# A change to a kernel

A Trainium2 kernel in raw Bass. Each change is traced through the code before it is run; then its result is given, and at the end why.

## The inputs

From the reference program:

~~~python
kernel_name = 'mk_lm_tower_d1_tok_ids512_r4_3669be'
~~~

The reference program's inputs, by name, type and shape:

~~~text
x: int32 [8, 512]
L0_tok_emb_weight: float32 [125, 128]
L0_tok_conv_weight: float32 [128, 1, 2]
L0_attn_init_states: float32 [4, 64]
L0_attn_A: float32 [64, 64]
L0_attn_B: float32 [128, 256]
L0_attn_C: float32 [256, 128]
L0_attn_D: float32 [128, 128]
L0_ffn_ln_g: float32 [128]
L0_ffn_ln_b: float32 [128]
L0_ffn_attn_w: float32 [128, 128]
L0_ffn_attn_b: float32 [128]
L0_ffn_gate_w: float32 [8, 128]
L0_ffn_fc1_w: float32 [8, 512, 128]
L0_ffn_fc1_b: float32 [8, 512]
L0_ffn_fc2_w: float32 [8, 128, 512]
L0_ffn_fc2_b: float32 [8, 128]
L0_ffn_next_w: float32 [128, 128]
L0_ffn_next_b: float32 [128]
~~~

## The kernel

This version passes the check below. Parts that the changes do not touch are left out, as marked.

~~~python
from contextlib import ExitStack
import concourse.bass as bass
import numpy as np
from concourse import mybir
ALU = mybir.AluOpType
ACT = mybir.ActivationFunctionType
AX = mybir.AxisListType
F32 = mybir.dt.float32
BF16 = mybir.dt.bfloat16
F32R = mybir.dt.float32r
I32 = mybir.dt.int32
P = 128
NB = 8
L = 512
T = 16
NCH = L // T
NG = 2
GB = NB // NG
VOC = 125
NH, DH = 4, 64
NP = NH * DH // P
CH = 128
NE, HID = 8, 512
HC = HID // P
TQ = P // NCH
NQ = T // TQ
EXT = T + 1
HALF = L // 2
QMAX = 127.0
EPS = 1e-5
ROUND = 12582912.0
E2 = float(np.exp(np.float32(2.0)))
NS = 2
LEVELS = NCH.bit_length() - 1
HID_SLOTS = 4
CORR_SLOTS = 4
DVE_ROUND = NB - 2
HT_SLOTS = 4
LAG = 4
PA_COLS = dict(a=P, at=P, b=NP * P, init=NP, ln_g=1, ln_b=1, attn_b=1, next_b=1,
               fc1_b=NE * HC, fc2_b=NE)
PC_COLS = dict(ident=P, iota=1)
PB_COLS = dict(nw=CH, c=NP * CH, d=CH, attn=CH)
def spans(cols):
    out, at = {}, 0
    for name, n in cols.items():
        out[name] = slice(at, at + n)
        at += n
    return out, at
PA, PA_N = spans(PA_COLS)
PB, PB_N = spans(PB_COLS)
PC, PC_N = spans(PC_COLS)
def build(nc, ids, rows, emb, conv, pack_a, pack_b, pack_c, sel, fc1, fc2, out):
    with ExitStack() as ctx:
        def sb(name, shape, dt=F32):
            return ctx.enter_context(nc.sbuf_tensor(name, shape, dt))
        def sem(name):
            return ctx.enter_context(nc.semaphore(name))
# ... lines 59 to 64 left out
        with ExitStack() as embedding:
            def sb_embedding(name, shape, dt=F32):
                return embedding.enter_context(nc.sbuf_tensor(name, shape, dt))
# ... lines 68 to 77 left out
        out_p = [out_hi, sb("out_lo", [P, NE, HC * CH], F32R)]
# ... lines 79 to 93 left out
        with ExitStack() as scan_only:
            def sb_scan(name, shape):
                return scan_only.enter_context(nc.sbuf_tensor(name, shape, F32))
# ... lines 97 to 100 left out
        gel = sb("gel", [P, 2, L])
        res = sb("res", [P, 2, L])
# ... lines 103 to 107 left out
        X = sb("X", [P, NG, NP * GB, T, NCH])
        corr = sb("corr", [P, CORR_SLOTS, NP * GB, NCH])
        E = sb("E", [P, NG, NP * GB, NCH])
# ... lines 111 to 118 left out
        with ExitStack() as early:
            def sb_early(name, shape, dt=F32):
                return early.enter_context(nc.sbuf_tensor(name, shape, dt))
# ... lines 122 to 132 left out
        hT = sb("hT", [P, HT_SLOTS, L])
        xa = sb("xa", [P, NQ * CH])
        xaT_p = [sb(f"xaT_p{s}", [P, 2, 2, HALF], F32R) for s in range(NS)]
        bank = [ctx.enter_context(nc.psum_tensor(f"bank{n}", [P, 512], F32)) for n in range(8)]
# ... lines 137 to 167 left out
        fc1_done, hid_ready, o_done, gel_ready = sem("fc1_done"), sem("hid_ready"), sem("o_done"), sem("gel_ready")
        hid_lo_dve = sem("hid_lo_dve")
        fc1_split, fused_lo_ready, xaT_lo_ready, hid_lo_ready = (
            sem("fc1_split"), sem("fused_lo_ready"), sem("xaT_lo_ready"), sem("hid_lo_ready"))
        res_ready = sem("res_ready")
        stored = [sem("stored0"), sem("stored1")]
        def powers(n0, n1):
            return pw[:, n0:n1 + 1, :].rearrange("p n m -> p (n m)")
        a1, a1t = pa[:, PA["a"]], pa[:, PA["at"]]
        prep = [
# ... lines 178 to 191 left out
        N_POW = len(prep)
        N_PREP = N_POW + 1
        PARTS = ((0, 0), (1, 0), (0, 1))
        def step_of(n):
            return pw[:, T, :] if n == 0 else pk[:, n, :]
        def ks_src(g, lv):
            return E[:, g, :, 0:NCH - 2 ** lv]
        def ks_dst(g, lv):
            return E[:, g, :, 2 ** lv:NCH]
        def ks_bank(g, lv):
            n = NP * GB * (NCH - 2 ** lv)
            return bank[(2, 6)[g]][:, 0:n].rearrange("p (a k) -> p a k", a=NP * GB)
        def x_step(g, i):
            return X[:, g, :, i, :]
        def expert(b, half):
            return (2 * b + half) % NE
        G0_STEPS = (0, 0, 0, 0, 0, 1, 2, 3, 4, 6)
        U_DVE = (2, 2, 2, 2, 2, 4, 4, 4)
        PREP_ROUND = ((1, 0), (1, 0), (1, 0), (1, 1), (1, 1), (1, 1), (1, 1), (1, 1), (1, 1), (1, 1))
        FUSE_STEPS = (6, 7, 8, 9, 12, 13, 14, 15)
        FUSED_FRONT = len(FUSE_STEPS) * NP // HC
        WITH_SECOND = 8
        PLAN = (
            ("step",), ("step",), ("step",), ("doubling", "fuse"), ("doubling", "fuse"), (), (), (),
            ("doubling", "fuse"), ("doubling", "fuse"), ("doubling",), (),
            ("second",), ("second",), ("second",), ("second",),
            ("second", "second"), ("second", "second"), ("second", "second"), ("second", "second"),
            ("second",), ("second",), ("second",), ("second",))
        def embed_round_steps(b):
            return range(sum(G0_STEPS[:b]), sum(G0_STEPS[:b + 1]))
        def prep_tasks(b, after):
            first = sum(map(sum, PREP_ROUND[:b])) + (PREP_ROUND[b][0] if after else 0)
            return range(first, first + PREP_ROUND[b][after])
        def numbered(plan):
            done, out = dict(step=LEVELS + WITH_SECOND, doubling=0, fuse=FUSED_FRONT, second=0), []
            for names in plan:
                place = []
                for name in names:
                    place.append((name, done[name]))
                    done[name] += 1
                out.append(place)
            assert done == dict(step=T, doubling=LEVELS, fuse=NE, second=T)
            return out
        plan = numbered(PLAN)
        def scan_work(j, n):
            return plan[8 * (j + 3) + n]
        P2_BANKS = ((4, 5, 0, 1), (6, 7))
        def fuse_bank(e):
            return bank[(0 if e < FUSED_FRONT else 4) + e % 2]
        def second_bank(g, i):
            return bank[P2_BANKS[g][i % len(P2_BANKS[g])]][:, 0:NP * GB * NCH]
        def out_bank(b):
            return bank[0 if b >= NB - 3 and (NB - 1 - b) % 2 == 0 else 7]
        def wait_low(engine, part):
            k = part - 8 * DVE_ROUND
            if k < 0:
                engine.wait_ge(hid_lo_ready, part + 1)
            elif k % 2 == 0:
                engine.wait_ge(hid_lo_ready, 8 * DVE_ROUND + k // 2 + 1)
            else:
                engine.wait_ge(hid_lo_dve, k // 2 + 1)
        with nc.Block() as block:
            @block.sync
            def _(sp):
                sp.dma_start(emb_w[:], emb).then_inc(ld_emb, 16)
                sp.dma_start(ids_i[:], ids).then_inc(ld_ids, 16)
                sp.dma_start(rowsel[:].rearrange("r j p -> r (j p)"), rows).then_inc(ld_ids, 16)
                sp.dma_start(pa[:], pack_a).then_inc(ld_pa, 16)
                sp.dma_start(pw[:, 1, :], pack_a[:, PA["a"]]).then_inc(ld_pa, 16)
                sp.dma_start(pb[:], pack_b).then_inc(ld_pb, 16)
                sp.dma_start(fc2_w[:].rearrange("p (e m) -> p e m", e=NE), fc2).then_inc(ld_fc2, 16)
                sp.dma_start(sel_f[:], sel).then_inc(ld_sel, 16)
                sp.dma_start(fc1_w[:], fc1).then_inc(ld_fc1, 16)
                for b in range(NB):
                    sp.wait_ge(res_ready, b + 1)
                    sp.dma_start(out[b], res[:, b % 2, :]).then_inc(stored[b % 2], 16)
                for s in range(2):
                    sp.wait_ge(stored[s], 16 * (NB // 2))
            @block.gpsimd
            def _(pool):
                nc.gpsimd.memset(ones1[:], 1.0).then_inc(pool_const, 1)
                nc.gpsimd.memset(neg_half[:], -0.5).then_inc(pool_const, 1)
                link = [0]
                def chained(ins):
                    link[0] += 1
                    ins.then_inc(pool_link, 1)
                    pool.wait_ge(pool_link, link[0])
                pool.wait_ge(pool_const, 2)
                pool.wait_ge(ld_pa, 32)
                for g in range(NG):
                    for a in range(NP):
                        nc.gpsimd.tensor_copy(E[:, g, a * GB:(a + 1) * GB, 0],
                                              pa[:, PA["init"]][:, a:a + 1].broadcast_to([P, GB])).then_inc(init_ready, 1)
                for b in range(NB):
                    pool.wait_ge(mv1_ready, b + 1)
                    r = rstd1[:, b, :]
                    chained(nc.gpsimd.tensor_scalar(tmp1[:, 0, :], mv1[:, b, :, 1], EPS, None, ALU.add))
                    chained(nc.gpsimd.tensor_tensor(r, tmp1[:, 0, :], neg_half[:, 0:NQ], ALU.pow))
                    chained(nc.gpsimd.tensor_tensor(tmp1[:, 1, :], mv1[:, b, :, 0], r, ALU.mult))
                    nc.gpsimd.tensor_scalar(shift1[:, b, :], tmp1[:, 1, :], -1.0, None, ALU.mult).then_inc(rstd1_ready, 1)
                pool.wait_ge(ld_sel, 16)
                nc.gpsimd.tensor_copy(sel_r[:], sel_f[:]).then_inc(sel_ready, 1)
                for e in range(NE):
                    if e == 0:
                        pool.wait_ge(ld_fc1, 16)
                    s = slice(e * HID, (e + 1) * HID)
                    chained(nc.gpsimd.tensor_copy(fc1_p[0][:, s], fc1_w[:, s]))
                    nc.gpsimd.tensor_tensor(fc1_p[1][:, s], fc1_w[:, s], fc1_p[0][:, s].bitcast(F32),
                                            ALU.subtract).then_inc(fc1_split, 1)
                for j in range(-3, NB):
                    for n in range(8):
                        if 0 <= j < DVE_ROUND or (j >= DVE_ROUND and n % 2 == 0):
                            m, (half, c) = 8 * j + n, divmod(n, HC)
                            pool.wait_ge(hid_ready, m + 1)
                            if j >= 1:
                                pool.wait_ge(o_done, 2 * (j - 1) + half + 1)
                            nc.gpsimd.tensor_tensor(hid_p[1][:, half, c, :], hid_f[:, m % HID_SLOTS, :],
                                                    hid_p[0][:, half, c, :].bitcast(F32),
                                                    ALU.subtract).then_inc(hid_lo_ready, 1)
                        if j < 0:
                            for what, i in scan_work(j, n):
                                if what == "doubling":
                                    pool.wait_ge(ks_copied, i + 1)
                                    nc.gpsimd.tensor_tensor(ks_dst(1, i), ks_dst(1, i), corr[:, i % 2, :, 2 ** i:NCH],
                                                            ALU.add).then_inc(ks_ready[1], 1)
                                if what == "second":
                                    pool.wait_ge(corr_ready, i + 1)
                                    nc.gpsimd.tensor_tensor(x_step(1, i), x_step(1, i), corr[:, i % CORR_SLOTS],
                                                            ALU.add).then_inc(x2_ready[1], 1)
                        b = j + 2
                        if n == 3 and 0 <= b < NB:
                            pool.wait_ge(v2_ready, b + 1)
                            nc.gpsimd.tensor_tensor(rstd2[:, b, :, :].rearrange("p s q -> p (s q)"),
                                                    sq[:, b % 2, :, :].rearrange("p s q -> p (s q)"), neg_half[:],
                                                    ALU.pow).then_inc(rstd2_ready, 1)
            @block.scalar
            def _(act):
                act.dma_start(conv_w[:], conv[0:1, :].broadcast_to([P, 2 * CH])).then_inc(ld_conv, 16)
                act.dma_start(pc[:], pack_c).then_inc(ld_pc, 16)
                act.wait_ge(pool_const, 1)
                nc.scalar.activation(warm[:], ones1[0:1, 0:1], ACT.Gelu)
                def copy_out_prep(t):
                    act.wait_ge(prep_done, t + 1)
                    src = bank[4 + t % 2]
                    if t < N_POW:
                        dst = prep[t][0]
                        nc.scalar.activation(dst, src[:, 0:dst.shape[1]], ACT.Copy).then_inc(prep_ready, 1)
                    else:
                        nc.scalar.activation(attn_m[:], src[:, P:P + CH], ACT.Copy)
                        nc.scalar.activation(attn_c[:], src[:, 0:1], ACT.Identity, bias=pa[:, PA["attn_b"]])
                        nc.scalar.activation(out_c[:], src[:, 1:1 + NE], ACT.Identity,
                                             bias=pa[:, PA["next_b"]]).then_inc(prep_ready, 1)
                def copy_fused(e):
                    act.wait_ge(fused_done, e + 1)
                    nc.scalar.activation(out_p[0][:, e, :], fuse_bank(e)[:], ACT.Copy).then_inc(fused_ready, 1)
                def copy_step(g, i):
                    for a in range(NP):
                        act.wait_ge(step_done[g], NP * i + a + 1)
                        src = bank[6 + a][:, 0:GB * NCH].rearrange("p (b k) -> p b k", k=NCH)
                        s = slice(a * GB, (a + 1) * GB)
                        nc.scalar.activation(X[:, g, s, i, :], src, ACT.Copy).then_inc(x_ready[g], 1)
                        if i == T - 1:
                            nc.scalar.activation(E[:, g, s, 1:NCH], src[:, :, 0:NCH - 1],
                                                 ACT.Copy).then_inc(ends_ready[g], 1)
                act.wait_ge(ld_pa, 32)
                for b in range(NB + 2):
                    if b < NB:
                        act.wait_ge(gat_done, b + 1)
                        if b == 0:
                            act.wait_ge(tab_ready, 1)
                        nc.scalar.activation(h[:, b, :], bank[2][:], ACT.Relu, scale=scale_h[:]).then_inc(h_ready, 1)
                    for t in prep_tasks(b, 0):
                        copy_out_prep(t)
                    if b >= 2:
                        act.wait_ge(u_t_done, b - 1)
                        nc.scalar.activation(uT[:, b - 2, :, :].rearrange("p i k -> p (i k)"), bank[3][:],
                                             ACT.Copy).then_inc(uT_ready, 1)
                    for t in prep_tasks(b, 1):
                        copy_out_prep(t)
                    if 1 <= b <= NB and U_DVE[b - 1] < NQ:
                        act.wait_ge(rstd1_ready, b)
                        if b == 1:
                            act.wait_ge(h_ready, 1)
                        if b >= 3:
                            act.wait_ge(u_t_done, b - 2)
                        for q in range(U_DVE[b - 1], NQ):
                            s = slice(q * CH, (q + 1) * CH)
                            last = nc.scalar.activation(u[:, (b - 1) % 2, s], h[:, b - 1, s], ACT.Identity,
                                                        scale=rstd1[:, b - 1, q:q + 1], bias=shift1[:, b - 1, q:q + 1])
                        last.then_inc(u_act_ready, 1)
                    for i in embed_round_steps(b):
                        copy_step(0, i)
                for t in range(sum(map(sum, PREP_ROUND)), N_PREP):
                    copy_out_prep(t)
                for lv in range(LEVELS):
                    copy_step(1, lv)
                for i in range(LEVELS, LEVELS + WITH_SECOND):
                    copy_step(1, i)
                def gelu_out(j):
                    act.wait_ge(o_done, 2 * j + 2)
                    if j >= 2:
                        act.wait_ge(res_ready, j - 1)
                    for half in range(2):
                        e = expert(j, half)
                        s = slice(half * HALF, (half + 1) * HALF)
                        last = nc.scalar.activation(gel[:, j % 2, s], out_bank(j)[:, s], ACT.Gelu,
                                                    bias=out_c[:, e:e + 1])
                    last.then_inc(gel_ready, 1)
                for j in range(-3, NB):
                    for n in range(8):
                        if j < 0:
                            for what, i in scan_work(j, n):
                                if what == "step":
                                    copy_step(1, i)
                                if what == "second":
                                    act.wait_ge(p2_done[1], i + 1)
                                    if i == 0:
                                        act.wait_ge(ks_ready[1], LEVELS)
                                    if i >= CORR_SLOTS:
                                        act.wait_ge(x2_ready[1], i + 1 - CORR_SLOTS)
                                    nc.scalar.activation(corr[:, i % CORR_SLOTS], second_bank(1, i).rearrange(
                                        "p (a k) -> p a k", k=NCH), ACT.Copy).then_inc(corr_ready, 1)
                                if what == "fuse":
                                    copy_fused(i)
                                if what == "doubling":
                                    act.wait_ge(ks_done[1], i + 1)
                                    if i >= 2:
                                        act.wait_ge(ks_ready[1], i - 1)
                                    nc.scalar.activation(corr[:, i % 2, :, 2 ** i:NCH], ks_bank(1, i),
                                                         ACT.Copy).then_inc(ks_copied, 1)
                        if n == LAG - 1 and j >= 1:
                            gelu_out(j - 1)
                        if j >= 0:
                            m, (half, c) = 8 * j + n, divmod(n, HC)
                            act.wait_ge(fc1_done, m + 1)
                            if m >= HID_SLOTS:
                                wait_low(act, m - HID_SLOTS)
                            if j >= 1:
                                act.wait_ge(o_done, 2 * (j - 1) + half + 1)
                            e = expert(j, half)
                            bias = pa[:, PA["fc1_b"]][:, e * HC + c:e * HC + c + 1]
                            src = bank[5 + n % 2][:, 0:HALF]
                            full = nc.scalar.activation(hid_f[:, m % HID_SLOTS, :], src, ACT.Gelu, bias=bias)
                            if j < DVE_ROUND:
                                nc.scalar.activation(hid_p[0][:, half, c, :], src, ACT.Gelu,
                                                     bias=bias).then_inc(hid_ready, 1)
                            else:
                                full.then_inc(full_ready, 1)
                        b = j + 3
                        if n == 2 and b < NB:
                            act.wait_ge(rt_done, b + 1)
                            if b >= 2:
                                act.wait_ge(R_done, 2 * (b - 1))
                            nc.scalar.activation(r_T[:, b % 2, :], bank_rt, ACT.Copy).then_inc(rT_ready, 1)
                        b = j + 1
                        if n == 2 and 0 <= b < NB:
                            act.wait_ge(xa_t_done, b + 1)
                            if b >= 2:
                                act.wait_ge(fc1_done, 8 * (b - 1))
                            nc.scalar.activation(
                                xaT_p[0][:, b % 2, :, :].rearrange("p s (i k) -> p s i k", i=T),
# ... lines 453 to 455 left out
                        if n == 4 and 0 <= b < NB:
                            act.wait_ge(h_t_done, b + 1)
                            if b >= HT_SLOTS:
                                act.wait_ge(res_ready, b + 1 - HT_SLOTS)
                            nc.scalar.activation(hT[:, b % HT_SLOTS, :], bank[4][:], ACT.Copy).then_inc(hT_ready, 1)
                gelu_out(NB - 1)
            @block.vector
            def _(dve):
                link = [0]
                def chained(ins):
                    link[0] += 1
                    ins.then_inc(dve_link, 1)
                    dve.wait_ge(dve_link, link[0])
# ... lines 469 to 478 left out
                chained(nc.vector.tensor_scalar(q_c[:], conv_w[:], inv_c[:], None, ALU.mult))
                nc.vector.tensor_scalar(q_c[:], q_c[:], ROUND, -ROUND, ALU.add, ALU.add).then_inc(q_c_ready, 1)
                dve.wait_ge(ld_ids, 32)
                nc.vector.tensor_scalar(ids_b[:], ids_i[:], -1.0, float(VOC - 1), ALU.max, ALU.min).then_inc(ids_ready, 1)
# ... lines 483 to 494 left out
                def one_hot(b):
                    for s in range(2):
                        n = 2 * b + s
                        dve.wait_ge(idb_done, n + 1)
                        if b >= 2:
                            dve.wait_ge(gat_done, b - 1)
                        w = EXT * NCH // 2
                        nc.vector.tensor_scalar(onehot[:, b % 2, s * w:(s + 1) * w], bank[n % 2][0:VOC, 0:w],
                                                pc[0:VOC, PC["iota"]], None, ALU.is_equal).then_inc(oh_ready, 1)
                def statistics(b, st, st_ready, mv, mv_ready):
                    for q in range(NQ):
                        last = nc.vector.bn_stats(st[:, b % 2, q, :], h[:, b, q * CH:(q + 1) * CH])
                    last.then_inc(st_ready, 1)
                    dve.wait_ge(st_ready, b + 1)
                    for q in range(NQ):
                        last = nc.vector.bn_aggr(mv[:, b, q, :], st[:, b % 2, q, :])
                    last.then_inc(mv_ready, 1)
# ... lines 512 to 534 left out
                dve.wait_ge(ld_pc, 16)
                nc.vector.tensor_scalar(centre[:], ident, -1.0 / CH, None, ALU.add).then_inc(centre_ready, 1)
                def ks_add(lv):
                    dve.wait_ge(ks_done[0], lv + 1)
                    nc.vector.tensor_tensor(ks_dst(0, lv), ks_dst(0, lv), ks_bank(0, lv), ALU.add).then_inc(ks_ready[0], 1)
                def p2_add(i):
                    dve.wait_ge(p2_done[0], i + 1)
                    src = second_bank(0, i).rearrange("p (a k) -> p a k", k=NCH)
                    nc.vector.tensor_tensor(x_step(0, i), x_step(0, i), src, ALU.add).then_inc(x2_ready[0], 1)
                def fused_lo(e):
                    dve.wait_ge(fused_ready, e + 1)
                    nc.vector.tensor_tensor(out_p[1][:, e, :], fuse_bank(e)[:], out_p[0][:, e, :].bitcast(F32),
                                            ALU.subtract).then_inc(fused_lo_ready, 1)
# ... lines 548 to 550 left out
                for e in range(FUSED_FRONT):
                    dve.wait_ge(fused_done, e + 1)
                    nc.vector.tensor_copy(out_p[0][:, e, :], fuse_bank(e)[:]).then_inc(fused_ready, 1)
                    fused_lo(e)
                for lv in range(LEVELS):
# ... lines 556 to 558 left out
                def scan_part(j, places):
                    for n in places:
                        for what, i in scan_work(j, n):
                            if what == "fuse":
                                fused_lo(i)
                def high_parts(j, places):
                    if DVE_ROUND <= j < NB:
                        for n in places:
                            half, c = divmod(n, HC)
                            m = 8 * j + n
                            dve.wait_ge(full_ready, m + 1 - 8 * DVE_ROUND)
                            dve.wait_ge(o_done, 2 * (j - 1) + half + 1)
                            nc.vector.tensor_copy(hid_p[0][:, half, c, :],
                                                  hid_f[:, m % HID_SLOTS, :]).then_inc(hid_ready, 1)
                            if n % 2 == 1:
                                dve.wait_ge(hid_ready, m + 1)
                                nc.vector.tensor_tensor(hid_p[1][:, half, c, :], hid_f[:, m % HID_SLOTS, :],
                                                        hid_p[0][:, half, c, :].bitcast(F32),
                                                        ALU.subtract).then_inc(hid_lo_dve, 1)
                for j in range(-3, NB + 1):
                    b = j + 1
                    if 0 <= b < NB:
# ... lines 581 to 584 left out
                        for q in range(NQ):
                            s = slice(q * CH, (q + 1) * CH)
                            last = nc.vector.scalar_tensor_tensor(
                                out=xa[:, s], in0=bank[4][:, s], scalar=rstd2[:, b, 1, q:q + 1],
                                in1=xp[:, s], op0=ALU.mult, op1=ALU.add)
                        last.then_inc(xa_ready, 1)
                    if j < 0:
# ... lines 592 to 597 left out
                                amax[:, b % 2, :, 2 * a:2 * a + 2],
                                bank[a][:].rearrange("p (q n d) -> p q n d", q=NQ, n=2), AX.X, ALU.max,
                                apply_absolute_value=True)
                        last.then_inc(amax_ready, 1)
                        dve.wait_ge(amax_ready, b + 1)
                        chained(nc.vector.reciprocal(rcp[:, b % 2, :],
                                                     amax[:, b % 2, :, :].rearrange("p q n -> p (q n)")))
                        if b >= 2:
                            dve.wait_ge(rt_done, b - 1)
                        hi = r_s[:, b % 2, 0, :]
                        chained(nc.vector.tensor_scalar(hi.bitcast(F32R), rcp[:, b % 2, :], E2, None, ALU.mult))
                        nc.vector.scalar_tensor_tensor(out=r_s[:, b % 2, 1, :], in0=rcp[:, b % 2, :], scalar=E2,
                                                       in1=hi, op0=ALU.mult, op1=ALU.subtract).then_inc(rs_ready, 1)
                    if j < 0:
                        scan_part(j, [1])
                    b = j + 1
                    if 0 <= b < NB:
                        dve.wait_ge(xaT_ready, b + 1)
                        if b >= 2:
                            dve.wait_ge(fc1_done, 8 * (b - 1))
                        for half in range(2):
                            view = "p (i k) -> p i k"
                            last = nc.vector.scalar_tensor_tensor(
                                out=xaT_p[1][:, b % 2, half, :].rearrange(view, i=T),
                                in0=bank[3][:].rearrange("p (i s k) -> p s i k", i=T, s=2)[:, half],
                                scalar=attn_c[:],
                                in1=xaT_p[0][:, b % 2, half, :].bitcast(F32).rearrange(view, i=T),
                                op0=ALU.add, op1=ALU.subtract)
                        last.then_inc(xaT_lo_ready, 1)
                    b = j + 2
                    if 0 <= b < NB:
                        dve.wait_ge(y_done, b + 1)
                        nc.vector.tensor_tensor(h[:, b, :], h[:, b, :], bank[2][:], ALU.add).then_inc(h2_ready, 1)
                        dve.wait_ge(h2_ready, b + 1)
                        statistics(b, st2, st2_ready, mv2, mv2_ready)
                        if b >= 2:
                            dve.wait_ge(rstd2_ready, b - 1)
                        dve.wait_ge(mv2_ready, b + 1)
                        v, t = mv2[:, b, :, 1], sq[:, b % 2]
                        nc.vector.tensor_scalar(t[:, 0, :], v, EPS, None, ALU.add)
                        nc.vector.tensor_scalar(t[:, 1, :], v, 1.0 + EPS, EPS * EPS, ALU.mult,
                                                ALU.add).then_inc(v2_ready, 1)
                    if j < 0:
                        scan_part(j, [2])
                    high_parts(j, range(0, 4))
                    b = j + 3
                    if b < NB:
                        g, bb = divmod(b, GB)
                        if b == 0:
                            dve.wait_ge(fc1_split, NE)
                        for a in range(NP):
                            dve.wait_ge(R_done, 2 * b + a + 1)
                            if b >= 2:
                                dve.wait_ge(y_done, b - 1)
                            nc.vector.tensor_tensor(xh[:, b % 2, a, :],
                                                    X[:, g, a * GB + bb, :, :].rearrange("p i k -> p (i k)"),
                                                    bank[a][:], ALU.mult).then_inc(xh_ready, 1)
                    if j < 0:
                        scan_part(j, [3, 4, 5])
                    high_parts(j, range(4, 6))
                    if j >= 1:
                        o = j - 1
                        dve.wait_ge(gel_ready, o + 1)
                        dve.wait_ge(hT_ready, o + 1)
                        if o >= 2:
                            dve.wait_ge(stored[o % 2], 16 * (o // 2))
                        view = "p (s i k) -> p s i k"
                        nc.vector.tensor_tensor(res[:, o % 2, :].rearrange(view, s=2, i=T),
                                                gel[:, o % 2, :].rearrange(view, s=2, i=T),
                                                hT[:, o % HT_SLOTS, :].rearrange("p (i s k) -> p s i k", s=2, i=T),
                                                ALU.add).then_inc(res_ready, 1)
                    b = j + 2
                    if 0 <= b < NB:
                        dve.wait_ge(rstd2_ready, b + 1)
                        for q in range(NQ):
                            s = slice(q * CH, (q + 1) * CH)
                            last = nc.vector.tensor_scalar(xp[:, s], h[:, b, s], mv2[:, b, q, 0:1],
                                                           rstd2[:, b, 0, q:q + 1], ALU.subtract, ALU.mult)
                        last.then_inc(xp_ready, 1)
                    if j < 0:
                        scan_part(j, [6, 7])
                    high_parts(j, range(6, 8))
            @block.tensor
            def _(pe):
                mm = nc.tensor.matmul
                def prepare(t):
                    if t >= 2:
                        pe.wait_ge(prep_ready, t - 1)
                    dst = bank[4 + t % 2]
                    if t < N_POW:
                        out_, lhs, rhs, need = prep[t]
                        if need > max(t - 1, 0):
                            pe.wait_ge(prep_ready, need)
                        last = mm(dst[:, 0:out_.shape[1]], lhs, rhs, start=True, stop=True)
                    else:
                        pe.wait_ge(ld_pb, 16)
                        mm(dst[:, 0:1], pb[:, PB["attn"]], pa[:, PA["ln_b"]], start=True, stop=True)
                        mm(dst[:, 1:1 + NE], pb[:, PB["nw"]], pa[:, PA["fc2_b"]], start=True, stop=True)
                        pe.wait_ge(centre_ready, 1)
                        pe.wait_ge(attn_g_ready, 1)
                        last = mm(dst[:, P:P + CH], centre[:], attn_g[:], start=True, stop=True)
                    last.then_inc(prep_done, 1)
                def fuse_piece(e, c):
# ... lines 701 to 713 left out
                def fuse(e):
                    for c in range(HC):
                        fuse_piece(e, c)
                def spread_ids(b):
                    for s in range(2):
                        n = 2 * b + s
                        if n >= 2:
                            pe.wait_ge(oh_ready, n - 1)
                        mm(bank[n % 2][:, 0:EXT * NCH // 2], rowsel[:, n, :], ids_b[:], start=True,
                           stop=True).then_inc(idb_done, 1)
                def gather(b):
                    pe.wait_ge(oh_ready, 2 * b + 2)
                    if b >= 1:
                        pe.wait_ge(h_ready, b)
                    for q in range(NQ):
                        for n, (tap, part) in enumerate([(0, 0), (0, 1), (1, 0), (1, 1)]):
                            at = (q * TQ + tap) * NCH
                            last = mm(bank[2][:, q * CH:(q + 1) * CH], onehot[:, b % 2, at:at + P], tab[:, part, tap, :],
                                      start=(n == 0), stop=(n == 3))
                    last.then_inc(gat_done, 1)
                def transpose_u(b):
                    pe.wait_ge(u_ready, b + 1)
                    pe.wait_ge(u_act_ready, sum(n < NQ for n in U_DVE[:b + 1]))
                    if b >= 1:
                        pe.wait_ge(uT_ready, b)
                    for q in range(NQ):
                        s = slice(q * CH, (q + 1) * CH)
                        last = nc.tensor.transpose(bank[3][:, s], u[:, b % 2, s], ident)
                    last.then_inc(u_t_done, 1)
                def scan_step(g, i):
                    if i == 0:
                        pe.wait_ge(uT_ready, GB * (g + 1))
                    w = GB * NCH
                    for a in range(NP):
                        if i >= 1:
                            pe.wait_ge(x_ready[g], NP * (i - 1) + a + 1)
                        elif g == 1:
                            pe.wait_ge(ends_ready[0], a + 1)
                        last = mm(bank[6 + a][:, 0:w], pa[:, PA["b"]][:, a * P:(a + 1) * P],
                                  uT[:, g * GB:(g + 1) * GB, i, :], start=True, stop=(i == 0))
                        if i >= 1:
                            last = mm(bank[6 + a][:, 0:w], a1, X[:, g, a * GB:(a + 1) * GB, i - 1, :],
                                      start=False, stop=True)
                        last.then_inc(step_done[g], 1)
                        if g == 0 and i in FUSE_STEPS:
                            fuse_piece(*divmod(FUSE_STEPS.index(i) * NP + a, HC))
                def ks_step(g, lv):
                    if lv == 0:
                        pe.wait_ge(init_ready, NG * NP)
                        pe.wait_ge(ends_ready[g], NP)
                        pe.wait_ge(prep_ready, N_POW)
                        pe.wait_ge(h_ready, NB)
                    else:
                        pe.wait_ge(ks_ready[g], lv)
                    mm(ks_bank(g, lv), step_of(lv), ks_src(g, lv), start=True, stop=True).then_inc(ks_done[g], 1)
                def second_pass(g, i):
                    if i == 0:
                        pe.wait_ge(ks_ready[g], LEVELS)
                        pe.wait_ge(prep_ready, N_PREP)
                        pe.wait_ge(fused_lo_ready, FUSED_FRONT)
                        pe.wait_ge(ends_ready[g], NP)
                    if i >= len(P2_BANKS[g]):
                        pe.wait_ge((x2_ready[0], corr_ready)[g], i + 1 - len(P2_BANKS[g]))
                    mm(second_bank(g, i), a1 if i == 0 else pw[:, i + 1, :],
                       E[:, g, :, :].rearrange("p a k -> p (a k)"), start=True, stop=True).then_inc(p2_done[g], 1)
                pe.wait_ge(ld_pc, 16)
# ... lines 780 to 782 left out
                pe.wait_ge(amax_row_ready, 1)
                mm(bank[7][:, 0:1], ones1[:], amax_row[:], start=True, stop=True).then_inc(amax_bc_done, 1)
                pe.wait_ge(ids_ready, 1)
                spread_ids(0)
                spread_ids(1)
                pe.wait_ge(ld_pa, 32)
                for b in range(NB + 2):
                    if b == 0:
                        pe.wait_ge(tab_ready, 1)
                    if b < NB:
                        gather(b)
                    if b + 2 < NB:
                        spread_ids(b + 2)
                    for t in prep_tasks(b, 0):
                        prepare(t)
                    if b >= 2:
                        transpose_u(b - 2)
                    for t in prep_tasks(b, 1):
                        prepare(t)
                    for i in embed_round_steps(b):
                        scan_step(0, i)
                for t in range(sum(map(sum, PREP_ROUND)), N_PREP):
                    prepare(t)
                for lv in range(LEVELS):
                    ks_step(0, lv)
                    scan_step(1, lv)
                for i in range(T):
                    second_pass(0, i)
                    if (i + 1) % (T // WITH_SECOND) == 0:
                        scan_step(1, LEVELS + i // (T // WITH_SECOND))
                def transpose_x(b):
                    g, bb = divmod(b, GB)
                    pe.wait_ge(x2_ready[g], T)
                    for a in range(NP):
                        if b >= 1:
                            pe.wait_ge(xh_ready, 2 * (b - 1) + a + 1)
                        for q in range(NQ):
                            last = nc.tensor.transpose(bank[a][:, q * P:(q + 1) * P],
                                                       X[:, g, a * GB + bb, q * TQ:(q + 1) * TQ, :].rearrange("p i k -> p (i k)"),
                                                       ident)
                        last.then_inc(xt_done, 1)
                def transpose_r(b):
                    pe.wait_ge(rs_ready, b + 1)
                    if b == 0:
                        pe.wait_ge(uT_ready, NB)
                    else:
                        pe.wait_ge(rT_ready, b)
                    if b >= 3:
                        pe.wait_ge(xaT_lo_ready, b - 2)
                    nc.tensor.transpose(bank_rt, r_s[:, b % 2, :, :].rearrange("p s n -> p (s n)"),
                                        ident).then_inc(rt_done, 1)
                def spread_r(b):
                    pe.wait_ge(rT_ready, b + 1)
                    pe.wait_ge(sel_ready, 1)
                    pe.wait_ge(amax_ready, b + 1)
                    for a in range(NP):
                        for q in range(NQ):
                            n = q * NP + a
                            last = mm(bank[a][:, q * P:(q + 1) * P], sel_r[:, n * P:(n + 1) * P], r_T[:, b % 2, :],
                                      start=True, stop=True)
                        last.then_inc(R_done, 1)
# ... lines 844 to 857 left out
                def transpose_h(b):
                    pe.wait_ge(h2_ready, b + 1)
                    if b == 0:
                        pe.wait_ge(fused_lo_ready, NE - 1)
                    else:
                        pe.wait_ge(xa_ready, b)
                    for q in range(NQ):
                        s = slice(q * CH, (q + 1) * CH)
                        last = nc.tensor.transpose(bank[4][:, s], h[:, b, s], ident)
                    last.then_inc(h_t_done, 1)
                def attn(b):
                    pe.wait_ge(hT_ready, b + 1)
                    for q in range(NQ):
                        s = slice(q * CH, (q + 1) * CH)
                        last = mm(bank[4][:, s], hT[:, b % HT_SLOTS, s], attn_m[:], start=True, stop=True)
                    last.then_inc(attn_done, 1)
                def transpose_xa(b):
                    pe.wait_ge(xa_ready, b + 1)
                    pe.wait_ge(rT_ready, min(b + 3, NB))
                    for q in range(NQ):
                        s = slice(q * CH, (q + 1) * CH)
                        last = nc.tensor.transpose(bank[3][:, s], xa[:, s], ident)
                    last.then_inc(xa_t_done, 1)
                def fc1_part(b, n):
                    half, c = divmod(n, HC)
                    e = expert(b, half)
                    if n == 0:
                        pe.wait_ge(xaT_ready, b + 1)
# ... lines 886 to 892 left out
                    elif before >= 0:
                        pe.wait_ge(hid_ready, before + 1)
                    for k, (w, m) in enumerate(PARTS):
                        if n == 0 and m == 1:
                            pe.wait_ge(xaT_lo_ready, b + 1)
                        last = mm(bank[5 + n % 2][:, 0:HALF], fc1_p[w][:, e * HID + c * P:e * HID + (c + 1) * P],
                                  xaT_p[m][:, b % 2, half, :], start=(k == 0), stop=(k == len(PARTS) - 1))
                    last.then_inc(fc1_done, 1)
                def out_part(part):
                    b, n = divmod(part, 8)
                    half, c = divmod(n, HC)
                    e = expert(b, half)
                    if n == 0:
                        if b == NB - 3:
                            pe.wait_ge(xh_ready, NP * NB)
                        if b >= NB - 3:
                            pe.wait_ge(gel_ready, b - 1)
                        elif b >= 1:
                            pe.wait_ge(gel_ready, b)
                    pe.wait_ge(hid_ready, part + 1)
                    for k, (w, m) in enumerate(PARTS):
                        if m == 1:
                            wait_low(pe, part)
                        last = mm(out_bank(b)[:, half * HALF:(half + 1) * HALF], out_p[w][:, e, c * CH:(c + 1) * CH],
                                  hid_p[m][:, half, c, :], start=(c == 0 and k == 0),
                                  stop=(c == HC - 1 and k == len(PARTS) - 1))
                    if c == HC - 1:
                        last.then_inc(o_done, 1)
                def fill(j, n):
                    if j < 0:
                        for what, i in scan_work(j, n):
                            if what == "fuse":
                                fuse(i)
                            else:
                                {"step": scan_step, "doubling": ks_step, "second": second_pass}[what](1, i)
                    else:
                        if n == LAG - 1 and j >= 1:
                            out_part(8 * j + n - LAG)
                        fc1_part(j, n)
                        if n != LAG - 1 and 8 * j + n >= LAG:
                            out_part(8 * j + n - LAG)
                for j in range(-3, NB):
# ... lines 935 to 964 left out
def kernel(x, L0_tok_emb_weight, L0_tok_conv_weight, L0_attn_init_states, L0_attn_A, L0_attn_B, L0_attn_C,
# ... lines 966 to 972 left out
    before = np.full((NB, 1, NCH), -1, ids.dtype)
    before[:, 0, 1:] = ids[:, T - 1, :-1]
    ids = np.concatenate([before, ids], 1).reshape(2 * NB, EXT * NCH // 2)
    def diag(a):
        out = np.zeros((P, P), a.dtype)
        out[:DH, :DH] = a
        out[DH:, DH:] = a
        return out
    A = f(L0_attn_A)
# ... lines 982 to 1003 left out
    args = {n: nc.dram_tensor(f"in_{n}", a.shape, mybir.dt.from_np(a.dtype), kind="ExternalInput").ap()
            for n, a in arrays.items()}
    out = nc.dram_tensor("out", (NB, P, L), F32, kind="ExternalOutput").ap()
# ... lines 1007 to 1011 left out
~~~

## The check

Each version is built for the chip and then run in the instruction-level simulator with its race detector on. The run must end, and the outputs must be finite and agree with the reference within bounds. A version can fail by a data race, a semaphore race, a deadlock, NaN or inf, wrong values, a read of memory that it has not written, or a refusal by the build. The simulator fills memory that was never written with NaN and refuses most reads of bytes that still belong to an earlier tile. The race detector takes semaphore waits and drains, with what follows from them, as order. Queue order serves between TensorE's matmuls and transposes, except in the row-tile case below; on another engine it does not order a compute instruction's write after an earlier compute instruction's read, whatever the distance. It also counts as data races, when nothing orders them, two engines on one PSUM bank and 32-partition quadrant, reads included; two matmuls from different row tiles of one tiling mode into one bank and quadrant; and two Pool instructions in which different Q7 cores both read or both write the same 16 partitions, the cores being counted from each operand's start partition. A wait on an engine's compute instruction covers its earlier compute instructions. Most reads of SBUF or PSUM bytes last written under another tensor's name are refused, padding included.

## Change 1, to the kernel above

~~~diff
--- before.py
+++ after.py
@@ -207,7 +207,7 @@
             return (2 * b + half) % NE
         G0_STEPS = (0, 0, 0, 0, 0, 1, 2, 3, 4, 6)
         U_DVE = (2, 2, 2, 2, 2, 4, 4, 4)
-        PREP_ROUND = ((1, 0), (1, 0), (1, 0), (1, 1), (1, 1), (1, 1), (1, 1), (1, 1), (1, 1), (1, 1))
+        PREP_ROUND = ((1, 0), (1, 0), (1, 0), (1, 1), (1, 1), (2, 1), (1, 1), (1, 1), (1, 1), (1, 1))
         FUSE_STEPS = (6, 7, 8, 9, 12, 13, 14, 15)
         FUSED_FRONT = len(FUSE_STEPS) * NP // HC
         WITH_SECOND = 8
@@ -219,6 +219,7 @@
             ("second",), ("second",), ("second",), ("second",))
         def embed_round_steps(b):
             return range(sum(G0_STEPS[:b]), sum(G0_STEPS[:b + 1]))
+        assert sum(map(sum, PREP_ROUND)) == N_PREP
         def prep_tasks(b, after):
             first = sum(map(sum, PREP_ROUND[:b])) + (PREP_ROUND[b][0] if after else 0)
             return range(first, first + PREP_ROUND[b][after])
@@ -262,11 +263,15 @@
                 sp.dma_start(fc2_w[:].rearrange("p (e m) -> p e m", e=NE), fc2).then_inc(ld_fc2, 16)
                 sp.dma_start(sel_f[:], sel).then_inc(ld_sel, 16)
                 sp.dma_start(fc1_w[:], fc1).then_inc(ld_fc1, 16)
-                for b in range(NB):
+                for b in range(NB - 1):
                     sp.wait_ge(res_ready, b + 1)
                     sp.dma_start(out[b], res[:, b % 2, :]).then_inc(stored[b % 2], 16)
-                for s in range(2):
-                    sp.wait_ge(stored[s], 16 * (NB // 2))
+                for half in range(2):
+                    b, s = NB - 1, slice(half * HALF, (half + 1) * HALF)
+                    sp.wait_ge(res_ready, NB + half)
+                    sp.dma_start(out[b][:, s], res[:, b % 2, s]).then_inc(stored[b % 2], 16)
+                sp.wait_ge(stored[0], 16 * (NB // 2))
+                sp.wait_ge(stored[1], 16 * (NB // 2 + 1))
             @block.gpsimd
             def _(pool):
                 nc.gpsimd.memset(ones1[:], 1.0).then_inc(pool_const, 1)
@@ -381,22 +386,25 @@
                         last.then_inc(u_act_ready, 1)
                     for i in embed_round_steps(b):
                         copy_step(0, i)
-                for t in range(sum(map(sum, PREP_ROUND)), N_PREP):
-                    copy_out_prep(t)
                 for lv in range(LEVELS):
                     copy_step(1, lv)
                 for i in range(LEVELS, LEVELS + WITH_SECOND):
                     copy_step(1, i)
                 def gelu_out(j):
-                    act.wait_ge(o_done, 2 * j + 2)
+                    last_batch = j == NB - 1
+                    if not last_batch:
+                        act.wait_ge(o_done, 2 * j + 2)
                     if j >= 2:
                         act.wait_ge(res_ready, j - 1)
                     for half in range(2):
+                        if last_batch:
+                            act.wait_ge(o_done, 2 * j + half + 1)
                         e = expert(j, half)
                         s = slice(half * HALF, (half + 1) * HALF)
                         last = nc.scalar.activation(gel[:, j % 2, s], out_bank(j)[:, s], ACT.Gelu,
                                                     bias=out_c[:, e:e + 1])
-                    last.then_inc(gel_ready, 1)
+                        if last_batch or half == 1:
+                            last.then_inc(gel_ready, 1)
                 for j in range(-3, NB):
                     for n in range(8):
                         if j < 0:
@@ -610,6 +618,7 @@
                                                        in1=hi, op0=ALU.mult, op1=ALU.subtract).then_inc(rs_ready, 1)
                     if j < 0:
                         scan_part(j, [1])
+                    high_parts(j, range(0, 2))
                     b = j + 1
                     if 0 <= b < NB:
                         dve.wait_ge(xaT_ready, b + 1)
@@ -639,7 +648,7 @@
                                                 ALU.add).then_inc(v2_ready, 1)
                     if j < 0:
                         scan_part(j, [2])
-                    high_parts(j, range(0, 4))
+                    high_parts(j, range(2, 4))
                     b = j + 3
                     if b < NB:
                         g, bb = divmod(b, GB)
@@ -661,11 +670,16 @@
                         dve.wait_ge(hT_ready, o + 1)
                         if o >= 2:
                             dve.wait_ge(stored[o % 2], 16 * (o // 2))
-                        view = "p (s i k) -> p s i k"
-                        nc.vector.tensor_tensor(res[:, o % 2, :].rearrange(view, s=2, i=T),
-                                                gel[:, o % 2, :].rearrange(view, s=2, i=T),
-                                                hT[:, o % HT_SLOTS, :].rearrange("p (i s k) -> p s i k", s=2, i=T),
-                                                ALU.add).then_inc(res_ready, 1)
+                        halves = [slice(0, 1), slice(1, 2)] if o == NB - 1 else [slice(0, 2)]
+                        for n, s in enumerate(halves):
+                            if n == 1:
+                                dve.wait_ge(gel_ready, NB + 1)
+                            view = "p (s i k) -> p s i k"
+                            nc.vector.tensor_tensor(
+                                res[:, o % 2, :].rearrange(view, s=2, i=T)[:, s],
+                                gel[:, o % 2, :].rearrange(view, s=2, i=T)[:, s],
+                                hT[:, o % HT_SLOTS, :].rearrange("p (i s k) -> p s i k", s=2, i=T)[:, s],
+                                ALU.add).then_inc(res_ready, 1)
                     b = j + 2
                     if 0 <= b < NB:
                         dve.wait_ge(rstd2_ready, b + 1)
@@ -801,8 +815,6 @@
                         prepare(t)
                     for i in embed_round_steps(b):
                         scan_step(0, i)
-                for t in range(sum(map(sum, PREP_ROUND)), N_PREP):
-                    prepare(t)
                 for lv in range(LEVELS):
                     ks_step(0, lv)
                     scan_step(1, lv)
~~~

### Trace

1. Hunks in diff order.
- `PREP_ROUND[5]` goes from `(1, 1)` to `(2, 1)`. This shifts preparation tasks between rounds (banks 4/5, `prep_done`, `prep_ready`).
- A new `assert sum(map(sum, PREP_ROUND)) == N_PREP`.
- Sync queue: batch 7 is stored as two half DMAs, on `res_ready` 8 and 9. The final waits are `stored[0]` 64 and `stored[1]` 80.
- ACT: the leftover `copy_out_prep` loop goes.
- ACT: `gelu_out(7)` waits `o_done` per half and increments `gel_ready` per half. It touches `gel[:, 1]` and `out_bank(7)`.
- DVE: `high_parts(j, range(0, 4))` is split, with places 0 and 1 moved ahead of the `xaT_p[1]` work.
- DVE: the residual add of batch 7 becomes two halves on `res`, `gel` and `hT`, with a wait `gel_ready` NB + 1.
- PE: the leftover `prepare` loop goes.

2. Does the assert hold? The old sum is 3·1 + 7·2 = 17 and the new one is 18. `N_PREP = len(prep) + 1`, and the `prep` entries are left out. The old leftover loop ran `range(17, N_PREP)`; with N_PREP = 18 it had exactly the one task that now moves. Nothing printed contradicts 18, so the assert is not counted as a fault.

3. Task order. For round 5, `first` = 3 + 2 = 5 after rounds 0 to 3 (1+1+1+2), and round 4 adds 2, so round 5 begins at t = 7. Tasks 7 and 8 come before `transpose_u(3)`, and 9 after it. Rounds 6, 7, 8 and 9 then hold 10/11, 12/13, 14/15 and 16/17. PE and ACT both call `prep_tasks`, so both follow one order.
`prepare(8)` waits `prep_ready` 7, or at most 8 if its operand is task 7. ACT reaches copies 7 and 8 after only `gat_done` 6, which PE has already issued. No cycle.

4. Task 17 now sits ahead of the group 0 steps of round 9 (steps 10 to 15). `prepare(17)` waits `prep_ready` 16, `ld_pb`, `centre_ready` and `attn_g_ready`. `centre` is written by DVE after its embedding rounds, which depend on u and statistics work that PE has already fed by `transpose_u(7)`. The producer of `attn_g` is in left-out lines and no guess is made; it is absent from the printed Pool stream. Bank 5 was released by task 15's copy, covered by `if t >= 2: pe.wait_ge(prep_ready, t - 1)`. `second_pass` keeps its `prep_ready, N_PREP` wait, so the removed loops take no needed order with them.

5. Store counts. `stored[1]` receives batches 1, 3, 5 and two halves of 7: 5·16 = 80, equal to `16 * (NB // 2 + 1)`. `stored[0]` gets 4·16 = 64. Could DVE's `stored[1]` wait of 48 for o = 7 be met by a batch 7 half? Those DMAs are issued only after `res_ready` 8, which that DVE add itself raises. Only batches 1, 3 and 5 can supply the 48. The 80 is a full count, so both DMAs must have landed.

6. Residual counts. `gel_ready` is 7 after batches 0 to 6, then 8 and 9. DVE waits `gel_ready` o + 1 = 8 for half 0 and `NB + 1` = 9 for half 1. `res_ready` gives 8 and 9 likewise. The split `[:, s]` views cover s = 0 and s = 1 of `res`, `gel` and `hT`, in the same index order as the half columns. SP reads columns 0 to 255 of `res[:, 1]` while DVE writes 256 to 511: disjoint SBUF bytes. Legal operands throughout.

7. The moved `high_parts`. At j = 6, places 0 and 1 wait `full_ready` 1 and 2, and `o_done` 11. The eleventh is raised by `out_part(43)`, which PE issues at j = 5, n = 7. ACT's Gelu for m = 48 and 49 needs `fc1_done` 49 and 50, and the `xaT_lo` half for batch 6 was written in DVE's j = 5 pass. ACT's `xa_t_done` wait for batch 7 comes after m = 50, so it does not stand before these two. Parts of `fc1_part` and the main PE loop are left out; on printed lines no cycle shows.

8. `gelu_out(7)`: which bank does each half use? `out_bank(7)` has `(NB - 1 - b) % 2 == 0`, so it is `bank[0]` for both halves. ACT reads `out_bank(j)[:, s]`: columns 0 to 255 for half 0, all 128 partitions. PE writes `out_bank(b)[:, half * HALF:(half + 1) * HALF]`: for half 1, columns 256 to 511 of the same bank 0, also all 128 partitions.

9. What orders them? Formerly ACT waited `o_done` 16, raised by `out_part(63)`, PE's final write to this bank. Now half 0 waits `o_done` 2·7 + 0 + 1 = 15. That is raised by the last matmul of `out_part(59)` (n = 3, c = HC - 1). Half 1 consists of parts 60 to 63, twelve matmuls.
Each is gated by `hid_ready` 61 to 64 and by `wait_low`. Those come from DVE and Pool, fed by ACT's hidden Gelus m = 60 to 63, which ACT issues before `gelu_out(NB - 1)`. None follows ACT's output Gelu. PE's `gel_ready` wait is at `n == 0` only, with value 6 for b = 7.

10. Could parts 60 to 63 finish before count 15? Part 59 is issued at j = 7, n = 7 (8·7 + 7 - 4 = 59), and `fill` never reaches 60, so the tail in the left-out lines must issue those parts. `o_done` 15 versus 16 also needs that order: `out_part(63)` raises the sixteenth. Even if a tail placed them elsewhere, ACT's wait would be met by the fifteenth increment without covering the sixteenth. Conversely, PE has no printed wait that would put half 1 after ACT's first read: `gel_ready` 8 appears only on DVE.

11. Do disjoint columns excuse it? The Trainium skill's PSUM page says two engines on one bank and 32-partition quadrant collide even at disjoint columns, reads included, and that the hardware neither stalls nor arbitrates. So ACT's read of bank 0, columns 0 to 255, and PE's writes to columns 256 to 511 are an unordered conflicting pair in all four quadrants.

12. Weighing. The preparation shift, store counts and semaphore values close, subject to the unseen `prep` length and main loop. The per-half output Gelu does not close: it reads bank 0 while the second half of batch 7 may still accumulate there, on every schedule without an order. The forecast is a data race, a PSUM bank conflict between `gelu_out(7)` half 0 and `out_part(60)` to `out_part(63)`.

Verdict before the run: it fails with a data race (chance of passing: 4 in 100).

### Result

The version failed with a data race.

~~~text
PsumBankConflict: PSUM bank conflict (core 0): Activation READ(bank0) and the earlier PE WRITE(bank0) both use PSUM bank 0, partitions 0-31, and nothing orders them: the earlier instruction is PE instruction #1102 and engine Activation is only synchronized with PE instructions through #1096.
Prior Instruction I-3485 :  PE Matmult wait:S[hid_lo_dve]>=7 out=[dt.float32@bank0_set+256:[[512, 128], [1, 256]]] in=[dt.float32r@hid_p1_set+1280:[[2048, 128], [1, 256]], dt.float32r@out_hi_set+3712:[[4096, 128], [1, 128]]] start_tensor_calc=False stop_tensor_calc=False tile_size=(128, 128) tile_position=(0, 0) 
Current Instruction I-1079 : ACT Activation wait:S[o_done]>=15 out=[dt.float32@gel_set+512:[[1024, 128], [1, 256]]] in=[dt.float32@bank0_set:[[512, 128], [1, 256]], dt.float32@out_c_set+6:[[8, 128], [1, 1]], 1, 0] func=ActivationFunctionType.Gelu  update:S[gel_ready]++1
~~~

## Trying a fix

Step 9 found it: I-1079 is half 0 of `gelu_out(7)` on `o_done` 15, and I-3485 writes `bank0_set+256` for part 61, past the covered #1096. A repair can separate the halves' banks; `bank[1]` is free once `xh_ready` reaches 16, which PE already awaits.

~~~diff
--- before.py
+++ after.py
@@ -242,6 +242,6 @@
         def second_bank(g, i):
             return bank[P2_BANKS[g][i % len(P2_BANKS[g])]][:, 0:NP * GB * NCH]
-        def out_bank(b):
-            return bank[0 if b >= NB - 3 and (NB - 1 - b) % 2 == 0 else 7]
+        def out_bank(b, half=0):
+            return bank[half if b == NB - 1 else 0 if b == NB - 3 else 7]
         def wait_low(engine, part):
             k = part - 8 * DVE_ROUND
@@ -402,5 +402,5 @@
                         e = expert(j, half)
                         s = slice(half * HALF, (half + 1) * HALF)
-                        last = nc.scalar.activation(gel[:, j % 2, s], out_bank(j)[:, s], ACT.Gelu,
+                        last = nc.scalar.activation(gel[:, j % 2, s], out_bank(j, half)[:, s], ACT.Gelu,
                                                     bias=out_c[:, e:e + 1])
                         if last_batch or half == 1:
@@ -926,5 +926,5 @@
                         if m == 1:
                             wait_low(pe, part)
-                        last = mm(out_bank(b)[:, half * HALF:(half + 1) * HALF], out_p[w][:, e, c * CH:(c + 1) * CH],
+                        last = mm(out_bank(b, half)[:, half * HALF:(half + 1) * HALF], out_p[w][:, e, c * CH:(c + 1) * CH],
                                   hid_p[m][:, half, c, :], start=(c == 0 and k == 0),
                                   stop=(c == HC - 1 and k == len(PARTS) - 1))
~~~

Half 1 of batch 7 now accumulates in `bank[1]`, so ACT's read of `bank[0]` meets no later PE write. Its first matmul has `start` set, and `o_done` 16 covers its read. The last printed users of `bank[1]` are the `xh` products, closed by the `xh_ready` wait in `out_part(40)`. The remaining risk is a left-out user of `bank[1]`, or a fault in the split add or stores that the abort hid; both look small. Chance of passing: 92 in 100.

The patched version passed the check.

The run confirms that the race is gone and that the split add, both half stores and the moved `high_parts` pass with it; no run tested those hunks alone, and the patched version was not run on a chip. The patch cures the fault and adds no wait, so batch 7's first output Gelu may still overlap parts 60 to 63. It gives up only the idle `bank[1]`. No other printed place needs mending.

## Why change 1 failed

The deciding rule is the PSUM page's and the check's: accesses by two engines to one bank and 32-partition quadrant conflict where nothing orders them, reads included, even at disjoint columns. The passing kernel kept it by waiting for `o_done` 16, after the last write to bank 0.

By that page an overlap on a chip raises `PSUM_COLLISION` and can spoil the read, so a run on a chip could end with an error and wrong values; it was not run there.

The trace in hindsight. Steps 8 to 11 decided it, and they hold; the run stopped on a matmul inside the range that they predicted, parts 60 to 63.

Step 2 left the length of `prep` open; the build got past the assert, so N_PREP is 18, as assumed. Step 10 inferred the tail that issues parts 60 to 63 from left-out lines; PE #1102 shows a matmul of that range issued. Step 4 left the producer of `attn_g` unseen and step 7 judged by the printed lines only; the patched version, which keeps both edits, passed the check, so neither gave a fault in it.

To carry over. When a change lets a reader start on part of a PSUM result by waiting for a smaller count, check whether the producer's remaining writes go to the same bank and 32-partition quadrant with nothing that orders them after the read, since disjoint columns do not separate two engines.
